# A change to a kernel

A Trainium2 kernel in Tile for eight cores. Each change is traced through the code before it is run; then its result is given, and at the end why.

## The inputs

From the reference program:

~~~python
kernel_name = 'mk_recurrent_d1_jaxref_r8_5aaa19'
_drawn_inputs = setup_float32
def setup_float32(seed: int=0):
    np.random.seed(seed)
    _w = jnp.asarray
    def _L0_attn_setup():
        import jax, jax.numpy as jnp
        import numpy as np
        KEY_DIM = 128
        SCALE = KEY_DIM ** (-0.5)
        key = jax.random.key(0)
        k1, k2, k3, k4 = jax.random.split(key, 4)
        B, S, E = (4, 256, 128)
        x = jax.random.normal(k1, (B, S, E), dtype=jnp.float32)
        WQ = jax.random.normal(k2, (KEY_DIM, E), dtype=jnp.float32) * E ** (-0.5)
        WK = jax.random.normal(k3, (KEY_DIM, E), dtype=jnp.float32) * E ** (-0.5)
        WV = jax.random.normal(k4, (KEY_DIM, E), dtype=jnp.float32) * E ** (-0.5)
        return {'x': x, 'WQ': WQ, 'WK': WK, 'WV': WV}
    _L0_attn_in = _L0_attn_setup()
    def _L0_ffn_setup():
        import jax, jax.numpy as jnp
        import numpy as np
        EPS = 1e-06
        N_EXPERTS = 8
        def _rms_norm(x, scale, eps=EPS):
            mean_sq = jnp.mean(x.astype(jnp.float32) ** 2, axis=-1, keepdims=True)
            s = scale.astype(jnp.float32) * jax.lax.rsqrt(mean_sq + eps)
            return x * s.astype(x.dtype)
        def _dist2(x, y):
            nx = jnp.sum(x ** 2, axis=-1)[..., :, None]
            ny = jnp.sum(y ** 2, axis=-1)[..., None, :]
            return nx + ny - 2.0 * (x @ y.T)
        key = jax.random.key(0)
        ks = jax.random.split(key, 5)
        dim, hidden, E = (128, 256, N_EXPERTS)
        x = jax.random.normal(ks[0], (4, 256, dim), dtype=jnp.float32)
        scale = jnp.ones((dim,), dtype=jnp.float32)
        centroids = jax.random.normal(ks[1], (E, dim), dtype=jnp.float32)
        up_w = jax.random.normal(ks[2], (E, dim, hidden * 2), dtype=jnp.float32) * dim ** (-0.5)
        down_w = jax.random.normal(ks[3], (E, hidden, dim), dtype=jnp.float32) * hidden ** (-0.5)
        return {'x': x, 'scale': scale, 'centroids': centroids, 'up_w': up_w, 'down_w': down_w}
    _L0_ffn_in = _L0_ffn_setup()
    _d = {'L0_attn_x': _L0_attn_in['x'], 'L0_attn_WQ': _L0_attn_in['WQ'], 'L0_attn_WK': _L0_attn_in['WK'], 'L0_attn_WV': _L0_attn_in['WV'], 'L0_ffn_scale': _L0_ffn_in['scale'], 'L0_ffn_centroids': _L0_ffn_in['centroids'], 'L0_ffn_up_w': _L0_ffn_in['up_w'], 'L0_ffn_down_w': _L0_ffn_in['down_w']}
    _x0 = _d['L0_attn_x']
    _d['L0_attn_x'] = jax.random.normal(jax.random.fold_in(jax.random.key(0), 1), (4, 512, 128), dtype=_x0.dtype)
    del _x0
    return _d
def setup_float32(seed=0):
    import zlib
    import numpy as np
    out = dict(_drawn_inputs(seed))
    spreads = {'L0_ffn_scale': (1.0, 0.2)}
    factors = {}
    for name, (base, spread) in spreads.items():
        noise = np.random.default_rng([zlib.crc32(name.encode()), seed]).standard_normal(out[name].shape)
        drawn = base * np.exp(spread * noise) if base else spread * noise
        out[name] = jnp.asarray(drawn.astype(out[name].dtype))
    for name, factor in factors.items():
        out[name] = (out[name] * factor).astype(out[name].dtype)
    return out
def setup_inputs():
    return {k: jnp.asarray(v).astype(jnp.bfloat16) for k, v in setup_float32(0).items()}
~~~

## The kernel

This version passes the check below.

~~~python
from contextlib import ExitStack
import concourse.bass as bass
import concourse.tile as tile
from concourse import mybir
from concourse.libnrt import PhysicalAddress
from concourse.replica_groups import get_dma_mask_from_physical
BF = mybir.dt.bfloat16
F32 = mybir.dt.float32
ALU = mybir.AluOpType
ACT = mybir.ActivationFunctionType
AX = mybir.AxisListType
NEG = -1.0e30
SCALE = 128.0 ** -0.5
def input_shard_spec():
    return {"L0_attn_x": (("core_a", "core_b"), None, None)}
def kernel(tc, ins, outs):
    nc = tc.nc
    x, out = ins["L0_attn_x"], outs[0]
    wq, wk, wv = ins["L0_attn_WQ"], ins["L0_attn_WK"], ins["L0_attn_WV"]
    scale, cent = ins["L0_ffn_scale"], ins["L0_ffn_centroids"]
    up, down = ins["L0_ffn_up_w"], ins["L0_ffn_down_w"]
    mm = nc.tensor.matmul
    dve, act, gp, pe = nc.vector, nc.scalar, nc.gpsimd, nc.tensor
    with ExitStack() as es:
        pool = es.enter_context(tc.sbuf_pool(name="sb", bufs=1))
        ps = es.enter_context(tc.psum_pool(name="ps", bufs=1))
        def sb(shape, dt, name):
            return pool.tile(shape, dt, name=name)
        def bank(tag, name, dt=F32):
            return ps.tile([128, 512 if dt == F32 else 1024], dt, name=name, tag=tag)
        def fl(ap):
            return ap.rearrange("p a b -> p (a b)")
        every = [sb([128, 8, 128], BF, f"every{i}") for i in range(2)]
        res = [sb([128, 128], BF, f"res{i}") for i in range(2)]
        with tc.manual_schedule():
            x_sb = sb([128, 4, 128], BF, "x_sb")
            cent_sb = sb([8, 128], BF, "cent_sb")
            sc_d = sb([128, 1], BF, "sc_d")
            wqk = sb([128, 2, 128], BF, "wqk")
            wv_sb = sb([128, 128], BF, "wv_sb")
            up_sb = sb([128, 8, 512], BF, "up_sb")
            dn_sb = sb([128, 8, 2, 128], BF, "dn_sb")
            nc.sync.dma_start(out=x_sb[:], in_=x.rearrange("b (p j) e -> p (b j) e", p=128))
            act.preload_act_table_set("natural_log_exp_and_others")
            act.dma_start(out=sc_d[:], in_=scale.rearrange("(d o) -> d o", o=1))
            nc.sync.dma_start(out=cent_sb[:], in_=cent[:, :])
            act.dma_start(out=wqk[:, 0, :], in_=wq[:, :])
            nc.sync.dma_start(out=wqk[:, 1, :], in_=wk[:, :])
            nc.sync.dma_start(out=up_sb[:, 0:4], in_=up[0:4].rearrange("e d h -> d e h"))
            nc.sync.dma_start(out=wv_sb[:], in_=wv[:, :])
            nc.sync.dma_start(out=up_sb[:, 4:8], in_=up[4:8].rearrange("e d h -> d e h"))
            nc.sync.dma_start(out=dn_sb[:], in_=down.rearrange("e (p k) d -> p e k d", k=2))
            one = sb([128, 128], BF, "one")
            dve.memset(one[:], 1.0)
            zero = sb([128, 128], BF, "zero")
            dve.memset(zero[:], 0.0)
            cneg = sb([128, 128], F32, "cneg")
            dve.memset(cneg[:], -1.0 / 128)
            hneg = sb([128, 128], F32, "hneg")
            dve.memset(hneg[:], -0.5)
            eps = sb([128, 2], F32, "eps")
            dve.memset(eps[:, 0:1], 1e-5)
            dve.memset(eps[:, 1:2], 1e-11)
            V = sb([128, 4, 129], BF, "V")
            dve.memset(V[:, :, 128:129], 1.0)
            vpar = dve.partition_id() % 2
            ident = sb([128, 128], BF, "ident")
            gp.affine_select(out=ident[:], in_=one[:], pattern=[[1, 128]], compare_op=ALU.is_equal, fill=0.0, base=0, channel_multiplier=-1)
            mS = sb([128, 3, 128], BF, "mS")
            mT = sb([128, 3, 128], BF, "mT")
            for k, op in ((0, ALU.is_gt), (1, ALU.is_ge)):
                gp.affine_select(out=mS[:, k], in_=zero[:], pattern=[[-1, 128]], compare_op=op, fill=NEG, base=0, channel_multiplier=1)
            cmat = sb([128, 128], F32, "cmat")
            gp.affine_select(out=cmat[:], in_=cneg[:], pattern=[[1, 128]], compare_op=ALU.not_equal, fill=1.0 - 1.0 / 128, base=0, channel_multiplier=-1)
            for k, op in ((0, ALU.is_gt), (1, ALU.is_ge)):
                gp.affine_select(out=mT[:, k], in_=zero[:], pattern=[[1, 128]], compare_op=op, fill=NEG, base=0, channel_multiplier=-1)
            scf = sb([128, 1], F32, "scf")
            gp.tensor_copy(scf[:], sc_d[:])
            own = lambda i: bass.ds(vpar + 2 * i, 1)
            xv = x_sb[:].rearrange("p (i q) d -> p i q d", q=2)
            warm_t = bank("P2", "warm")
            def warm(n, w=512):
                for _ in range(n):
                    mm(warm_t[:, 0:w].rearrange("p (a b) -> p a b", b=128), lhsT=one[:], rhs=one[:].rearrange("p (a b) -> p a b", a=1).broadcast_to([128, w // 128, 128]), start=True, stop=True)
            warm(4)
            S = [bank(f"S{i}", f"S{i}") for i in range(2)]
            def prefill(dst, pair, kinds):
                for n, kd in enumerate(kinds):
                    mm(dst[:, 128 * n:128 * n + 128], lhsT=ident[:], rhs=pair[:, kd, :], start=(n == 0), stop=False, skip_group_check=True)
            xl = sb([128, 4, 128], BF, "xl")
            st = sb([128, 4, 6], F32, "st")
            mv = sb([128, 4, 2], F32, "mv")
            dve.tensor_copy(mS[:, 2], mS[:, bass.ds(vpar, 1), :])
            dve.bn_stats(out=st[:, 0], in_=x_sb[:, own(0), :])
            dve.bn_stats(out=st[:, 1], in_=x_sb[:, own(1), :])
            dve.bn_aggr(out=mv[:, 0], in_=st[:, 0])
            dve.tensor_copy(xl[:, 0:2].rearrange("p i (q d) -> p i q d", q=1), xv[:, :, bass.ds(vpar, 1), :])
            dve.bn_aggr(out=mv[:, 1], in_=st[:, 1])
            prefill(S[0], mS, (1, 0, 2, 0))
            p_c = bank("P0", "p_c", BF)
            pe.transpose(p_c[:, 0:8], cent_sb[:], ident[0:8, 0:8])
            p_x = bank("P1", "p_x", BF)
            for i in range(2):
                pe.transpose(p_x[:, 128 * i:128 * i + 128], xl[:, i], ident[:])
            c2 = sb([128, 8], F32, "c2")
            dve.tensor_tensor(c2[:], p_c[:, 0:8], sc_d[:].broadcast_to([128, 8]), ALU.mult)
            dve.tensor_copy(xl[:, 2:4].rearrange("p i (q d) -> p i q d", q=1), xv[:, :, bass.ds(vpar * -1 + 1, 1), :])
            lnv = sb([128, 2, 4], F32, "lnv")
            rs = sb([128, 2, 4], F32, "rs")
            act.activation(lnv[:, 1, 0:2], mv[:, 0:2, 1], ACT.Ln, bias=eps[:, 1:2], scale=1.0 + 1e-6)
            act.activation(lnv[:, 0, 0:2], mv[:, 0:2, 1], ACT.Ln, bias=eps[:, 0:1])
            act.activation(rs[:, :, 0:2], lnv[:, :, 0:2], ACT.Exp, scale=-0.5)
            xoT = sb([128, 256], BF, "xoT")
            act.copy(xoT[:], p_x[:, 0:256])
            sq = sb([128, 8], F32, "sq")
            act.activation(sq[:], p_c[:, 0:8], ACT.Square)
            dve.bn_stats(out=st[:, 2], in_=xl[:, 2])
            p_m = bank("P2", "p_m")
            mm(p_m[:, 0:8], lhsT=cmat[:], rhs=c2[:], start=True, stop=True)
            p_a = bank("P4", "p_a")
            mm(p_a[:, 0:128], lhsT=wqk[:, 0], rhs=wqk[:, 1], start=True, stop=True)
            p_n = bank("P3", "p_n")
            mm(p_n[:, 0:8], lhsT=hneg[:], rhs=sq[:], start=True, stop=True)
            cT = sb([128, 2, 8], BF, "cT")
            dve.bn_stats(out=st[:, 3], in_=xl[:, 3])
            dve.tensor_copy(cT[:, 0], p_m[:, 0:8])
            for i in range(2, 4):
                dve.bn_aggr(out=mv[:, i], in_=st[:, i])
            dve.tensor_tensor(cT[:, 1], p_m[:, 0:8], cT[:, 0], ALU.subtract)
            cnb = sb([128, 8], F32, "cnb")
            act.copy(cnb[:], p_n[:, 0:8])
            act.activation(lnv[:, 0, 2:4], mv[:, 2:4, 1], ACT.Ln, bias=eps[:, 0:1])
            act.activation(rs[:, 0, 2:4], lnv[:, 0, 2:4], ACT.Exp, scale=-0.5)
            A = sb([128, 128], BF, "A")
            act.copy(A[:], p_a[:, 0:128])
            xn = sb([128, 4, 128], BF, "xn")
            def norm(j):
                dve.tensor_scalar(xn[:, j], xl[:, j], mv[:, j, 0:1], rs[:, 0, j:j + 1], ALU.subtract, ALU.mult)
            xr = sb([128, 2, 128], BF, "xr")
            for i in range(2):
                gp.tensor_scalar(xr[:, i], xl[:, i], mv[:, i, 0:1], rs[:, 1, i:i + 1], ALU.subtract, ALU.mult)
            p_l = bank("P5", "p_l")
            prefill(S[1], mS, (1, 1, 1, 2))
            for i in range(2):
                for k in range(2):
                    mm(p_l[:, 8 * i:8 * i + 8], lhsT=xoT[:, 128 * i:128 * i + 128], rhs=cT[:, k], start=(k == 0), stop=(k == 1))
            lg = sb([128, 2, 8], F32, "lg")
            lmax = sb([128, 2], F32, "lmax")
            oh = sb([128, 2, 8], BF, "oh")
            norm(0)
            for i in range(2):
                dve.scalar_tensor_tensor(lg[:, i], p_l[:, 8 * i:8 * i + 8], rs[:, 1, i:i + 1], cnb[:], ALU.mult, ALU.add)
            norm(1)
            dve.tensor_reduce(lmax[:], lg[:], AX.X, ALU.max)
            norm(2)
            for i in range(2):
                dve.tensor_scalar(oh[:, i], lg[:, i], lmax[:, i:i + 1], None, ALU.is_ge)
            norm(3)
            dve.tensor_copy(mT[:, 2], mT[:, bass.ds(vpar, 1), :])
            xnT = sb([128, 4, 128], BF, "xnT")
            xrT = sb([128, 2, 128], BF, "xrT")
            wvT = sb([128, 128], BF, "wvT")
            M = sb([128, 2, 8, 128], BF, "M")
            xre = sb([128, 2, 8, 128], BF, "xre")
            zT = sb([128, 256], BF, "zT")
            def mask_mm(pm, c0, i, e0, n):
                for k in range(n):
                    mm(pm[:, c0 + 128 * k:c0 + 128 * k + 128], lhsT=oh[:, i, e0 + k:e0 + k + 1].broadcast_to([128, 128]), rhs=ident[:], start=True, stop=True)
            def mask_copy(pm, c0, i, e0, n):
                act.copy(fl(M[:, i, e0:e0 + n]), pm[:, c0:c0 + 128 * n])
            def masked_in(i, e0, n):
                s_ = slice(e0, e0 + n)
                dve.tensor_tensor(xre[:, i, s_], xrT[:, i:i + 1].broadcast_to([128, n, 128]), M[:, i, s_], ALU.mult)
            p_w = bank("P1", "p_w", BF)
            pe.transpose(p_w[:, 0:128], wv_sb[:], ident[:])
            p_xn = bank("P0", "p_xn", BF)
            for j in range(2):
                pe.transpose(p_xn[:, 128 * j:128 * j + 128], xn[:, j], ident[:])
            p_r0 = bank("P2", "p_r0", BF)
            pe.transpose(p_r0[:, 0:128], xr[:, 0], ident[:])
            act.copy(fl(xnT[:, 0:2]), p_xn[:, 0:256])
            act.activation(xrT[:, 0], p_r0[:, 0:128], ACT.Copy, scale=scf[:])
            act.copy(wvT[:], p_w[:, 0:128])
            pma = bank("P3", "pma")
            pmb = bank("P4", "pmb")
            mask_mm(pma, 0, 0, 0, 2)
            mask_mm(pmb, 0, 0, 2, 2)
            p_z = bank("P5", "p_z")
            mm(p_z[:, 0:256], lhsT=A[:], rhs=fl(xnT[:, 0:2]), start=True, stop=True)
            mask_copy(pma, 0, 0, 0, 2)
            mask_copy(pmb, 0, 0, 2, 2)
            act.copy(zT[:], p_z[:, 0:256])
            masked_in(0, 0, 2)
            masked_in(0, 2, 2)
            p_xt = bank("P1", "p_xt", BF)
            for j in range(2, 4):
                pe.transpose(p_xt[:, 128 * j:128 * j + 128], xn[:, j], ident[:])
            act.copy(fl(xnT[:, 2:4]), p_xt[:, 256:512])
            pm = bank("P3", "pm1")
            mask_mm(pm, 0, 0, 4, 4)
            mask_copy(pm, 0, 0, 4, 4)
            masked_in(0, 4, 4)
            p_r1 = bank("P2", "p_r1", BF)
            pe.transpose(p_r1[:, 0:128], xr[:, 1], ident[:])
            act.activation(xrT[:, 1], p_r1[:, 0:128], ACT.Copy, scale=scf[:])
            ph = [None, None]
            def up_proj(i, h):
                for e in range(4 * h, 4 * h + 4):
                    for c in (2, 3, 0, 1):
                        v, k = divmod(c, 2)
                        mm(ph[i][:, 128 * c:128 * c + 128], lhsT=up_sb[:, e, 256 * v + k:256 * v + 256:2], rhs=xre[:, i, e], start=(e == 0 and c == 2), stop=(e == 7), skip_group_check=True)
            ph[0] = bank("P0", "h0")
            up_proj(0, 0)
            for i in range(2):
                mm(S[i][:], lhsT=zT[:, 128 * i:128 * i + 128], rhs=fl(xnT[:]), start=False, stop=True, skip_group_check=True)
            nmb = sb([128, 2], BF, "nmb")
            for i in range(2):
                dve.tensor_reduce(nmb[:, i:i + 1], S[i][:], AX.X, ALU.max, negate=True)
            for h, tag in ((0, "P4"), (1, "P1")):
                pm = bank(tag, f"pm{2 + h}")
                mask_mm(pm, 0, 1, 4 * h, 4)
                mask_copy(pm, 0, 1, 4 * h, 4)
                masked_in(1, 4 * h, 4)
            pT = sb([128, 4, 256], BF, "pT")
            T = [bank(("P2", "P3")[h], f"T{h}") for h in range(2)]
            for h in range(2):
                prefill(T[h], mT, ((1, 1, 0, 1), (2, 1, 0, 2))[h])
                for k in range(2):
                    mm(T[h][:, 256 * k:256 * k + 256], lhsT=xnT[:, 2 * h + k], rhs=zT[:], start=False, stop=False, skip_group_check=True)
            for h in range(2):
                for k in range(2):
                    for i in range(2):
                        c = 256 * k + 128 * i
                        mm(T[h][:, c:c + 128], lhsT=nmb[:, i:i + 1].broadcast_to([128, 128]), rhs=ident[:], start=False, stop=True, skip_group_check=True)
                act.activation(fl(pT[:, 2 * h:2 * h + 2]), T[h][:], ACT.Exp, scale=SCALE)
            act.preload_act_table(ACT.Silu)
            up_proj(0, 1)
            pv = bank("S0", "pv")
            for j in range(4):
                mm(pv[:, 128 * j:128 * j + 128], lhsT=xnT[:, j], rhs=wvT[:], start=True, stop=True)
            dve.tensor_copy(V[:, :, 0:128], pv[:].rearrange("p (a b) -> p a b", a=4))
            sg = sb([128, 2, 256], BF, "sg")
            ac = sb([128, 2, 2, 128], BF, "ac")
            ae = sb([128, 2, 8, 2, 128], BF, "ae")
            py = [None, None]
            g = sb([128, 2, 128], BF, "g")
            o_sb = sb([128, 2, 128], BF, "o_sb")
            rinv = sb([128, 2], F32, "rinv")
            def masked_act(eng, i, q):
                in0 = ac[:, i].rearrange("p (o k) t -> p o k t", o=1).broadcast_to([128, 2, 2, 128])
                in1 = M[:, i, 2 * q:2 * q + 2].rearrange("p e (o t) -> p e o t", o=1).broadcast_to([128, 2, 2, 128])
                eng.tensor_tensor(ae[:, i, 2 * q:2 * q + 2], in0, in1, ALU.mult)
            def activate(i):
                act.activation(sg[:, i], ph[i][:, 256:512], ACT.Silu)
                dve.tensor_tensor(fl(ac[:, i]), sg[:, i], ph[i][:, 0:256], ALU.mult)
                masked_act(gp, i, 3)
                for q in range(3):
                    masked_act(dve, i, q)
            def down_proj(i):
                mm(py[i][:, 0:128], lhsT=ident[:], rhs=xn[:, i], start=True, stop=False, skip_group_check=True)
                for e in range(8):
                    for k in range(2):
                        mm(py[i][:, 0:128], lhsT=ae[:, i, e, k], rhs=dn_sb[:, e, k], start=False, stop=(e == 7 and k == 1), skip_group_check=True)
            def attend(i):
                po = bank(("P4", "P1")[i], f"po{i}")
                for j in range(4):
                    mm(po[:, 0:129], lhsT=pT[:, j, 128 * i:128 * i + 128], rhs=V[:, j], start=(j == 0), stop=(j == 3))
                return po
            def attend_out(i, po):
                dve.reciprocal(rinv[:, i:i + 1], po[:, 128:129])
                act.activation(o_sb[:, i], po[:, 0:128], ACT.Copy, scale=rinv[:, i:i + 1])
            def finish(eng, i):
                act.activation(g[:, i], py[i][:, 0:128], ACT.Silu)
                eng.tensor_tensor(g[:, i], g[:, i], o_sb[:, i], ALU.mult)
                eng.tensor_tensor(res[i][:], g[:, i], xl[:, i], ALU.add)
            activate(0)
            ph[1] = bank("P5", "h1")
            up_proj(1, 0)
            po0 = attend(0)
            up_proj(1, 1)
            po1 = attend(1)
            py[0] = bank("S1", "py0")
            py[1] = bank("P0", "py1")
            activate(1)
            attend_out(0, po0)
            attend_out(1, po1)
            down_proj(0)
            finish(dve, 0)
            down_proj(1)
            finish(dve, 1)
        ov = out.rearrange("b (p i q) e -> i p b (q e)", p=128, i=2)
        with tc.collective(replica_groups=[list(range(8))], shared_outs=[t[:] for t in every], sems=2) as cc:
            for arm in tc.SwitchCoreId([mybir.EngineType.Pool, mybir.EngineType.SP], n=128):
                lgc = arm.logical
                base = lgc - lgc % 8
                r = lgc % 8
                k = int(arm)
                chip = range(k - k % 8, k - k % 8 + 8)
                dst = [q for q in chip if PhysicalAddress.from_phys(q).to_logical() == base][0]
                pa = PhysicalAddress.from_phys(dst)
                mask = get_dma_mask_from_physical(k, dst)
                n = sum(bin(get_dma_mask_from_physical(q, dst)).count("1") for q in chip)
                for i in range(2):
                    cc.remote_dma(every[i][:, r, :], res[i][:], remote_sem=cc.sems[i], pid=pa.pnc, routing_id=pa.rid, dma_engine_mask=mask)
                if r == 0:
                    for i in range(2):
                        cc.wait_inc(cc.sems[i], n, acquire=[every[i][:]])
                        nc.sync.dma_start(out=ov[i], in_=every[i][:].rearrange("p (b q) e -> p b (q e)", b=4))
~~~

## The check

Each version is built for the chip and then run in the instruction-level simulator with its race detector on. The run must end, and the outputs must be finite and agree with the reference within bounds. A version can fail by a data race, a semaphore race, a deadlock, NaN or inf, wrong values, a read of memory that it has not written, or a refusal by the build. The simulator fills memory that was never written with NaN and refuses most reads of bytes that still belong to an earlier tile. Tile gives a tile its slot at its first write; tiles of one tag take their slots in the order in which the code first writes them, while other ready work may be reordered; a deadlock over slots is found when the kernel is built.

## Change 1, to the kernel above

~~~diff
--- before.py
+++ after.py
@@ -84,9 +84,10 @@
                     mm(warm_t[:, 0:w].rearrange("p (a b) -> p a b", b=128), lhsT=one[:], rhs=one[:].rearrange("p (a b) -> p a b", a=1).broadcast_to([128, w // 128, 128]), start=True, stop=True)
             warm(4)
             S = [bank(f"S{i}", f"S{i}") for i in range(2)]
-            def prefill(dst, pair, kinds):
+            def prefill(dst, pair, kinds, n0=0):
                 for n, kd in enumerate(kinds):
-                    mm(dst[:, 128 * n:128 * n + 128], lhsT=ident[:], rhs=pair[:, kd, :], start=(n == 0), stop=False, skip_group_check=True)
+                    c = 128 * (n0 + n)
+                    mm(dst[:, c:c + 128], lhsT=ident[:], rhs=pair[:, kd, :], start=(c == 0), stop=False, skip_group_check=True)
             xl = sb([128, 4, 128], BF, "xl")
             st = sb([128, 4, 6], F32, "st")
             mv = sb([128, 4, 2], F32, "mv")
@@ -97,13 +98,17 @@
             dve.tensor_copy(xl[:, 0:2].rearrange("p i (q d) -> p i q d", q=1), xv[:, :, bass.ds(vpar, 1), :])
             dve.bn_aggr(out=mv[:, 1], in_=st[:, 1])
             prefill(S[0], mS, (1, 0, 2, 0))
+            warm(1, 256)
             p_c = bank("P0", "p_c", BF)
             pe.transpose(p_c[:, 0:8], cent_sb[:], ident[0:8, 0:8])
+            warm(1, 256)
             p_x = bank("P1", "p_x", BF)
             for i in range(2):
                 pe.transpose(p_x[:, 128 * i:128 * i + 128], xl[:, i], ident[:])
             c2 = sb([128, 8], F32, "c2")
             dve.tensor_tensor(c2[:], p_c[:, 0:8], sc_d[:].broadcast_to([128, 8]), ALU.mult)
+            sq = sb([128, 8], F32, "sq")
+            act.activation(sq[:], p_c[:, 0:8], ACT.Square)
             dve.tensor_copy(xl[:, 2:4].rearrange("p i (q d) -> p i q d", q=1), xv[:, :, bass.ds(vpar * -1 + 1, 1), :])
             lnv = sb([128, 2, 4], F32, "lnv")
             rs = sb([128, 2, 4], F32, "rs")
@@ -112,15 +117,13 @@
             act.activation(rs[:, :, 0:2], lnv[:, :, 0:2], ACT.Exp, scale=-0.5)
             xoT = sb([128, 256], BF, "xoT")
             act.copy(xoT[:], p_x[:, 0:256])
-            sq = sb([128, 8], F32, "sq")
-            act.activation(sq[:], p_c[:, 0:8], ACT.Square)
             dve.bn_stats(out=st[:, 2], in_=xl[:, 2])
-            p_m = bank("P2", "p_m")
+            p_m = bank("P5", "p_m")
             mm(p_m[:, 0:8], lhsT=cmat[:], rhs=c2[:], start=True, stop=True)
+            p_n = bank("P3", "p_n")
+            mm(p_n[:, 0:8], lhsT=hneg[:], rhs=sq[:], start=True, stop=True)
             p_a = bank("P4", "p_a")
             mm(p_a[:, 0:128], lhsT=wqk[:, 0], rhs=wqk[:, 1], start=True, stop=True)
-            p_n = bank("P3", "p_n")
-            mm(p_n[:, 0:8], lhsT=hneg[:], rhs=sq[:], start=True, stop=True)
             cT = sb([128, 2, 8], BF, "cT")
             dve.bn_stats(out=st[:, 3], in_=xl[:, 3])
             dve.tensor_copy(cT[:, 0], p_m[:, 0:8])
@@ -139,8 +142,8 @@
             xr = sb([128, 2, 128], BF, "xr")
             for i in range(2):
                 gp.tensor_scalar(xr[:, i], xl[:, i], mv[:, i, 0:1], rs[:, 1, i:i + 1], ALU.subtract, ALU.mult)
-            p_l = bank("P5", "p_l")
             prefill(S[1], mS, (1, 1, 1, 2))
+            p_l = bank("P2", "p_l")
             for i in range(2):
                 for k in range(2):
                     mm(p_l[:, 8 * i:8 * i + 8], lhsT=xoT[:, 128 * i:128 * i + 128], rhs=cT[:, k], start=(k == 0), stop=(k == 1))
@@ -150,12 +153,12 @@
             norm(0)
             for i in range(2):
                 dve.scalar_tensor_tensor(lg[:, i], p_l[:, 8 * i:8 * i + 8], rs[:, 1, i:i + 1], cnb[:], ALU.mult, ALU.add)
-            norm(1)
-            dve.tensor_reduce(lmax[:], lg[:], AX.X, ALU.max)
-            norm(2)
+            for i in range(2):
+                dve.tensor_reduce(lmax[:, i:i + 1], lg[:, i], AX.X, ALU.max)
             for i in range(2):
                 dve.tensor_scalar(oh[:, i], lg[:, i], lmax[:, i:i + 1], None, ALU.is_ge)
-            norm(3)
+            for j in range(1, 4):
+                norm(j)
             dve.tensor_copy(mT[:, 2], mT[:, bass.ds(vpar, 1), :])
             xnT = sb([128, 4, 128], BF, "xnT")
             xrT = sb([128, 2, 128], BF, "xrT")
@@ -163,130 +166,137 @@
             M = sb([128, 2, 8, 128], BF, "M")
             xre = sb([128, 2, 8, 128], BF, "xre")
             zT = sb([128, 256], BF, "zT")
-            def mask_mm(pm, c0, i, e0, n):
+            def mask_mm(pm, i, e0, n):
                 for k in range(n):
-                    mm(pm[:, c0 + 128 * k:c0 + 128 * k + 128], lhsT=oh[:, i, e0 + k:e0 + k + 1].broadcast_to([128, 128]), rhs=ident[:], start=True, stop=True)
-            def mask_copy(pm, c0, i, e0, n):
-                act.copy(fl(M[:, i, e0:e0 + n]), pm[:, c0:c0 + 128 * n])
+                    mm(pm[:, 128 * k:128 * k + 128], lhsT=oh[:, i, e0 + k:e0 + k + 1].broadcast_to([128, 128]), rhs=ident[:], start=True, stop=True)
+            def mask_copy(pm, i, e0, n):
+                act.copy(fl(M[:, i, e0:e0 + n]), pm[:, 0:128 * n])
             def masked_in(i, e0, n):
                 s_ = slice(e0, e0 + n)
                 dve.tensor_tensor(xre[:, i, s_], xrT[:, i:i + 1].broadcast_to([128, n, 128]), M[:, i, s_], ALU.mult)
+            warm(3, 128)
             p_w = bank("P1", "p_w", BF)
             pe.transpose(p_w[:, 0:128], wv_sb[:], ident[:])
+            p_r0 = bank("P5", "p_r0", BF)
+            pe.transpose(p_r0[:, 0:128], xr[:, 0], ident[:])
+            act.activation(xrT[:, 0], p_r0[:, 0:128], ACT.Copy, scale=scf[:])
+            pma = bank("P3", "pma")
+            pmb = bank("P4", "pmb")
+            mask_mm(pma, 0, 0, 2)
+            mask_mm(pmb, 0, 2, 2)
+            mask_copy(pma, 0, 0, 2)
+            mask_copy(pmb, 0, 2, 2)
             p_xn = bank("P0", "p_xn", BF)
             for j in range(2):
                 pe.transpose(p_xn[:, 128 * j:128 * j + 128], xn[:, j], ident[:])
-            p_r0 = bank("P2", "p_r0", BF)
-            pe.transpose(p_r0[:, 0:128], xr[:, 0], ident[:])
             act.copy(fl(xnT[:, 0:2]), p_xn[:, 0:256])
-            act.activation(xrT[:, 0], p_r0[:, 0:128], ACT.Copy, scale=scf[:])
+            pm1 = bank("P3", "pm1")
+            mask_mm(pm1, 0, 4, 4)
+            masked_in(0, 0, 2)
+            masked_in(0, 2, 2)
             act.copy(wvT[:], p_w[:, 0:128])
-            pma = bank("P3", "pma")
-            pmb = bank("P4", "pmb")
-            mask_mm(pma, 0, 0, 0, 2)
-            mask_mm(pmb, 0, 0, 2, 2)
             p_z = bank("P5", "p_z")
             mm(p_z[:, 0:256], lhsT=A[:], rhs=fl(xnT[:, 0:2]), start=True, stop=True)
-            mask_copy(pma, 0, 0, 0, 2)
-            mask_copy(pmb, 0, 0, 2, 2)
-            act.copy(zT[:], p_z[:, 0:256])
-            masked_in(0, 0, 2)
-            masked_in(0, 2, 2)
             p_xt = bank("P1", "p_xt", BF)
             for j in range(2, 4):
                 pe.transpose(p_xt[:, 128 * j:128 * j + 128], xn[:, j], ident[:])
+            mask_copy(pm1, 0, 4, 4)
+            act.copy(zT[:], p_z[:, 0:256])
             act.copy(fl(xnT[:, 2:4]), p_xt[:, 256:512])
-            pm = bank("P3", "pm1")
-            mask_mm(pm, 0, 0, 4, 4)
-            mask_copy(pm, 0, 0, 4, 4)
             masked_in(0, 4, 4)
+            ph = {}
+            def up_proj(i, k, e0):
+                for e in range(e0, e0 + 4):
+                    for v in (1, 0):
+                        mm(ph[i, k][:, 128 * v:128 * v + 128], lhsT=up_sb[:, e, 256 * v + k:256 * v + 256:2], rhs=xre[:, i, e], start=(e == 0 and v == 1), stop=(e == 7), skip_group_check=True)
+            ph[0, 0] = bank("P0", "h00")
+            up_proj(0, 0, 0)
+            pm2 = bank("P4", "pm2")
+            mask_mm(pm2, 1, 0, 4)
             p_r1 = bank("P2", "p_r1", BF)
             pe.transpose(p_r1[:, 0:128], xr[:, 1], ident[:])
             act.activation(xrT[:, 1], p_r1[:, 0:128], ACT.Copy, scale=scf[:])
-            ph = [None, None]
-            def up_proj(i, h):
-                for e in range(4 * h, 4 * h + 4):
-                    for c in (2, 3, 0, 1):
-                        v, k = divmod(c, 2)
-                        mm(ph[i][:, 128 * c:128 * c + 128], lhsT=up_sb[:, e, 256 * v + k:256 * v + 256:2], rhs=xre[:, i, e], start=(e == 0 and c == 2), stop=(e == 7), skip_group_check=True)
-            ph[0] = bank("P0", "h0")
-            up_proj(0, 0)
             for i in range(2):
                 mm(S[i][:], lhsT=zT[:, 128 * i:128 * i + 128], rhs=fl(xnT[:]), start=False, stop=True, skip_group_check=True)
             nmb = sb([128, 2], BF, "nmb")
             for i in range(2):
                 dve.tensor_reduce(nmb[:, i:i + 1], S[i][:], AX.X, ALU.max, negate=True)
-            for h, tag in ((0, "P4"), (1, "P1")):
-                pm = bank(tag, f"pm{2 + h}")
-                mask_mm(pm, 0, 1, 4 * h, 4)
-                mask_copy(pm, 0, 1, 4 * h, 4)
-                masked_in(1, 4 * h, 4)
-            pT = sb([128, 4, 256], BF, "pT")
-            T = [bank(("P2", "P3")[h], f"T{h}") for h in range(2)]
-            for h in range(2):
-                prefill(T[h], mT, ((1, 1, 0, 1), (2, 1, 0, 2))[h])
-                for k in range(2):
-                    mm(T[h][:, 256 * k:256 * k + 256], lhsT=xnT[:, 2 * h + k], rhs=zT[:], start=False, stop=False, skip_group_check=True)
-            for h in range(2):
-                for k in range(2):
-                    for i in range(2):
-                        c = 256 * k + 128 * i
-                        mm(T[h][:, c:c + 128], lhsT=nmb[:, i:i + 1].broadcast_to([128, 128]), rhs=ident[:], start=False, stop=True, skip_group_check=True)
-                act.activation(fl(pT[:, 2 * h:2 * h + 2]), T[h][:], ACT.Exp, scale=SCALE)
+            mask_copy(pm2, 1, 0, 4)
+            pm3 = bank("P1", "pm3")
+            mask_mm(pm3, 1, 4, 4)
+            mask_copy(pm3, 1, 4, 4)
+            ph[0, 1] = bank("P5", "h01")
+            up_proj(0, 1, 0)
+            masked_in(1, 0, 4)
+            masked_in(1, 4, 4)
+            pT = sb([128, 2, 4, 128], BF, "pT")
+            T = [bank(("P2", "P3")[i], f"T{i}") for i in range(2)]
+            for i in range(2):
+                prefill(T[i], mT, ((1, 0, 2, 0), (1, 1, 1, 2))[i])
+                for j in range(4):
+                    mm(T[i][:, 128 * j:128 * j + 128], lhsT=xnT[:, j], rhs=zT[:, 128 * i:128 * i + 128], start=False, stop=False, skip_group_check=True)
+            up_proj(0, 0, 4)
+            for i in range(2):
+                for j in range(4):
+                    mm(T[i][:, 128 * j:128 * j + 128], lhsT=nmb[:, i:i + 1].broadcast_to([128, 128]), rhs=ident[:], start=False, stop=True, skip_group_check=True)
+                act.activation(fl(pT[:, i]), T[i][:], ACT.Exp, scale=SCALE)
             act.preload_act_table(ACT.Silu)
-            up_proj(0, 1)
+            up_proj(0, 1, 4)
             pv = bank("S0", "pv")
             for j in range(4):
                 mm(pv[:, 128 * j:128 * j + 128], lhsT=xnT[:, j], rhs=wvT[:], start=True, stop=True)
             dve.tensor_copy(V[:, :, 0:128], pv[:].rearrange("p (a b) -> p a b", a=4))
-            sg = sb([128, 2, 256], BF, "sg")
+            sg = sb([128, 2, 2, 128], BF, "sg")
             ac = sb([128, 2, 2, 128], BF, "ac")
-            ae = sb([128, 2, 8, 2, 128], BF, "ae")
+            ae = sb([128, 2, 2, 8, 128], BF, "ae")
             py = [None, None]
             g = sb([128, 2, 128], BF, "g")
             o_sb = sb([128, 2, 128], BF, "o_sb")
             rinv = sb([128, 2], F32, "rinv")
-            def masked_act(eng, i, q):
-                in0 = ac[:, i].rearrange("p (o k) t -> p o k t", o=1).broadcast_to([128, 2, 2, 128])
-                in1 = M[:, i, 2 * q:2 * q + 2].rearrange("p e (o t) -> p e o t", o=1).broadcast_to([128, 2, 2, 128])
-                eng.tensor_tensor(ae[:, i, 2 * q:2 * q + 2], in0, in1, ALU.mult)
-            def activate(i):
-                act.activation(sg[:, i], ph[i][:, 256:512], ACT.Silu)
-                dve.tensor_tensor(fl(ac[:, i]), sg[:, i], ph[i][:, 0:256], ALU.mult)
-                masked_act(gp, i, 3)
-                for q in range(3):
-                    masked_act(dve, i, q)
-            def down_proj(i):
+            def masked_act(eng, i, k, e0, n):
+                eng.tensor_tensor(ae[:, i, k, e0:e0 + n], ac[:, i, k:k + 1].broadcast_to([128, n, 128]), M[:, i, e0:e0 + n], ALU.mult)
+            def activate(i, k):
+                act.activation(sg[:, i, k], ph[i, k][:, 128:256], ACT.Silu)
+                dve.tensor_tensor(ac[:, i, k], sg[:, i, k], ph[i, k][:, 0:128], ALU.mult)
+                masked_act(gp, i, k, 6, 2)
+                masked_act(dve, i, k, 0, 4)
+                masked_act(dve, i, k, 4, 2)
+            def skip_add(i):
                 mm(py[i][:, 0:128], lhsT=ident[:], rhs=xn[:, i], start=True, stop=False, skip_group_check=True)
+            def down_proj(i, k):
                 for e in range(8):
-                    for k in range(2):
-                        mm(py[i][:, 0:128], lhsT=ae[:, i, e, k], rhs=dn_sb[:, e, k], start=False, stop=(e == 7 and k == 1), skip_group_check=True)
-            def attend(i):
-                po = bank(("P4", "P1")[i], f"po{i}")
+                    mm(py[i][:, 0:128], lhsT=ae[:, i, k, e], rhs=dn_sb[:, e, k], start=False, stop=(e == 7 and k == 1), skip_group_check=True)
+            def attend(i, tag):
+                po = bank(tag, f"po{i}")
                 for j in range(4):
-                    mm(po[:, 0:129], lhsT=pT[:, j, 128 * i:128 * i + 128], rhs=V[:, j], start=(j == 0), stop=(j == 3))
-                return po
-            def attend_out(i, po):
+                    mm(po[:, 0:129], lhsT=pT[:, i, j], rhs=V[:, j], start=(j == 0), stop=(j == 3))
                 dve.reciprocal(rinv[:, i:i + 1], po[:, 128:129])
                 act.activation(o_sb[:, i], po[:, 0:128], ACT.Copy, scale=rinv[:, i:i + 1])
             def finish(eng, i):
                 act.activation(g[:, i], py[i][:, 0:128], ACT.Silu)
                 eng.tensor_tensor(g[:, i], g[:, i], o_sb[:, i], ALU.mult)
                 eng.tensor_tensor(res[i][:], g[:, i], xl[:, i], ALU.add)
-            activate(0)
-            ph[1] = bank("P5", "h1")
-            up_proj(1, 0)
-            po0 = attend(0)
-            up_proj(1, 1)
-            po1 = attend(1)
-            py[0] = bank("S1", "py0")
-            py[1] = bank("P0", "py1")
-            activate(1)
-            attend_out(0, po0)
-            attend_out(1, po1)
-            down_proj(0)
+            activate(0, 0)
+            ph[1, 0] = bank("P4", "h10")
+            up_proj(1, 0, 0)
+            up_proj(1, 0, 4)
+            activate(0, 1)
+            ph[1, 1] = bank("P1", "h11")
+            attend(0, "S1")
+            up_proj(1, 1, 0)
+            up_proj(1, 1, 4)
+            activate(1, 0)
+            attend(1, "S0")
+            py[0] = bank("P0", "py0")
+            skip_add(0)
+            down_proj(0, 0)
+            down_proj(0, 1)
             finish(dve, 0)
-            down_proj(1)
+            activate(1, 1)
+            py[1] = bank("P5", "py1")
+            skip_add(1)
+            down_proj(1, 0)
+            down_proj(1, 1)
             finish(dve, 1)
         ov = out.rearrange("b (p i q) e -> i p b (q e)", p=128, i=2)
         with tc.collective(replica_groups=[list(range(8))], shared_outs=[t[:] for t in every], sems=2) as cc:
~~~

### Trace

1. Hunks in order.
- `prefill` gains `n0=0`. The column is `c = 128 * (n0 + n)` and start is `c == 0`.
- Two `warm(1, 256)` calls are added, before `p_c` and before `p_x`. They write `warm_t` (tag P2).
- `sq` moves up behind `c2`.
- `p_m` moves from P2 to P5. `p_n` now comes before `p_a`.
- `p_l` moves from P5 to P2, after `prefill(S[1], ...)`.
- `lmax` is reduced per `i`. stays; `norm(1)` and `norm(2)` move behind `oh`.
- The mask helpers lose `c0`. `warm(3, 128)` is added before `p_w`. `p_r0` moves from P2 to P5.
- `ph` becomes four tiles: h00 P0, h01 P5, h10 P4, h11 P1. `up_proj` takes (i, k, e0).
- `T` is split by query block (P2, P3). `pT` becomes [128,2,4,128].
- `sg` and `ae` get new layouts. po0 is on S1, po1 on S0, py0 on P0 and py1 on P5.

2. `prefill`. No call passes `n0`, so c runs 0, 128, 256, 384 and start is true only at 0, which equals `n == 0`. The start matmul clears the bank's bits on the written quadrants, and the other three column blocks find clear bits and overwrite, the behaviour the Trainium skill's PSUM page gives for a matmul without `first_mm`.

3. Shapes of `warm`. With w=256 the output is [128,2,128] and the rhs broadcasts to [128,2,128]. With w=128 both are [128,1,128]. The operands are legal, and `warm_t` is never read.

4. Tag P2, first writes in code order: `warm_t` (`warm(4)`), `p_l`, `p_r1`, `T[0]`. Every tag has one slot (`bufs=1`). The accessors of `warm_t` are now `warm(4)`, two `warm(1, 256)` and `warm(3, 128)`. The first three lie before `p_l`. `warm(3, 128)` stands after `mm(p_l[:, 8 * i:8 * i + 8], ...)`, just before `p_w = bank("P1", "p_w", BF)`.
Question: can `p_l` get the slot? A tile's release depends on all of its accessors, so the slot comes free only after `warm(3, 128)`. Both `p_l`'s matmuls and `warm(3, 128)` run on TensorE. In written order, `p_l`'s first matmul waits for the release, the release waits for `warm(3, 128)`, and that call stands behind `p_l`'s matmul. This is a cycle over the slot.

5. Can reordering open the cycle? `warm(3, 128)` reads only `one` and writes only `warm_t`, so as data it is ready early. A free scheduler could lift it above `p_l`, since it is not the first write of a tile of the tag and shares no data with `p_l`. However, the whole P2 chain sits in `with tc.manual_schedule():`, whose name says that the written order is the schedule. How that block is implemented is not printed. If it keeps the order, the cycle stands. In the version before the change, `warm_t` had no access after `p_m`'s first write, so nothing there shows that a late access to an earlier tile of a tag is accepted.

6. Tag P5: `p_m` (read by both `cT` lines), `p_r0` (read by `xrT[:, 0]`), `p_z` (read by the `zT` copy), `h01` (read by `activate(0, 1)`), `py1`. Each last read is written ahead of the next first write, so this chain is open.

7. Other tags.
- P0: `p_c` is read by `c2` and `sq`, then come `p_xn`, `h00`, and `py0`, whose `skip_add(0)` follows `activate(0, 0)`.
- P1: `p_x`, `p_w` (the `wvT` copy precedes `p_xt`), `p_xt`, `pm3`, `h11`.
- P3: `p_n`, `pma`, `pm1`, `T[1]`. P4: `p_a`, `pmb`, `pm2`, `h10`.
- S1: `S[1]` is read by `nmb`, then po0. S0: `S[0]`, then `pv` (read into `V`), then po1.
P2 is the only chain with an access to an old tile written after its successor's first write.

8. Cross-engine order. The ScalarE queue is FIFO: `xrT[:, 0]`, copies of pma and pmb, `xnT` 0:2, `wvT`, pm1, `zT`, `xnT` 2:4. On TensorE the transposes and masks that feed these stand ahead of what waits for them. pm1 needs pma's copy, which ScalarE does before the `xnT` copy. `p_xt` needs `wvT`, and `p_w` was written earlier. No second cycle shows here.

9. Values, `T`. Before, `T[h]` at column 256k+128i used kinds (1,1,0,1) and (2,1,0,2). Collected by query block, i=0 over j=0..3 gives 1,0,2,0 and i=1 gives 1,1,1,2, which are the new tuples. `pT[:, i, j]` is keys by queries, as `attend` needs.

10. Values, experts. `up_proj` starts a bank at e=0, v=1. The v=0 block at e=0 overwrites on clear bits. The later call with e0=4 never starts a group, and e=7 stops it. Gate columns 128:256 pass through Silu and multiply columns 0:128. `ae[:, i, k, e]` meets `dn_sb[:, e, k]`: hidden index 2p+k on both sides. The py group starts in `skip_add`, takes 16 matmuls and stops at e=7, k=1.

11. Coverage and legality. `masked_act` writes experts 6..7 on gp, and 0..3 and 4..5 on dve, so all eight precede `down_proj`. gp touches only SBUF (`ac`, `M`, `ae`). `xre` parts 0:2, 2:4 and 4:8 are written before their readers. `norm(1)` precedes the `p_xn` transposes, and `lmax` columns 0 and 1 are both written before `oh`.

12. Weighing. The arithmetic, shapes and remaining tags hold together. The one fault is tag P2: `p_l` needs the slot of `warm_t` while `warm(3, 128)` still has to write `warm_t` behind it on the same engine. Under the written order this is certain, and a deadlock over slots would be reported at the build, before any value exists. What could rescue it is lifting `warm(3, 128)` ahead of `p_l`, which `manual_schedule` makes unlikely. The forecast is a deadlock.

Verdict before the run: it deadlocks (chance of passing: 25 in 100).

### Result

The version deadlocked.

~~~text
concourse.bass_interp.DeadlockException: Deadlock detected!
Tile p_l_226 (needed by I-227, InstMatmult from kernel.py::149) is waiting for a slot of tag 'P2' of pool 'ps' (bufs=1); all of that tag's slots are held by warm_160.
If the tiles on a line above must be live at the same time, raise bufs= for their tag or give some of them another tag.
Core 0, ins I-228, InstMatmult from kernel.py::149 deadlocked waiting for instruction I-227, InstMatmult from kernel.py::149 to start in instruction I-228
Core 0, ins I-229, InstMatmult from kernel.py::149 deadlocked waiting for instruction I-228, InstMatmult from kernel.py::149 to start in instruction I-229
Core 0, ins I-235, InstTensorScalarPtr from kernel.py::155 deadlocked waiting for instruction I-228, InstMatmult from kernel.py::149 to complete in instruction I-235
Core 0, ins I-235, InstTensorScalarPtr from kernel.py::155 deadlocked waiting for instruction I-230, InstMatmult from kernel.py::149 to complete in instruction I-235
Core 0, ins I-236, InstTensorScalarPtr from kernel.py::155 deadlocked waiting for instruction I-235, InstTensorScalarPtr from kernel.py::155 to start in instruction I-236
Core 0, ins I-237, InstTensorReduce from kernel.py::157 deadlocked waiting for instruction I-235, InstTensorScalarPtr from kernel.py::155 to complete in instruction I-237
Core 0, ins I-237, InstTensorReduce from kernel.py::157 deadlocked waiting for instruction
~~~

## Trying a fix

Step 4 found it: `warm_160` is `warm_t`, the holder of the single P2 slot, and `p_l_226` is wanted by I-227, while `warm(3, 128)` is written later. The late filler needs its own tile; P1, free between `p_x` and `p_w`, keeps its place.

~~~diff
--- before.py
+++ after.py
@@ -80,7 +80,7 @@
             xv = x_sb[:].rearrange("p (i q) d -> p i q d", q=2)
             warm_t = bank("P2", "warm")
-            def warm(n, w=512):
+            def warm(n, w=512, t=warm_t):
                 for _ in range(n):
-                    mm(warm_t[:, 0:w].rearrange("p (a b) -> p a b", b=128), lhsT=one[:], rhs=one[:].rearrange("p (a b) -> p a b", a=1).broadcast_to([128, w // 128, 128]), start=True, stop=True)
+                    mm(t[:, 0:w].rearrange("p (a b) -> p a b", b=128), lhsT=one[:], rhs=one[:].rearrange("p (a b) -> p a b", a=1).broadcast_to([128, w // 128, 128]), start=True, stop=True)
             warm(4)
             S = [bank(f"S{i}", f"S{i}") for i in range(2)]
@@ -175,5 +175,5 @@
                 s_ = slice(e0, e0 + n)
                 dve.tensor_tensor(xre[:, i, s_], xrT[:, i:i + 1].broadcast_to([128, n, 128]), M[:, i, s_], ALU.mult)
-            warm(3, 128)
+            warm(3, 128, bank("P1", "warm2"))
             p_w = bank("P1", "p_w", BF)
             pe.transpose(p_w[:, 0:128], wv_sb[:], ident[:])
~~~

The last access to `warm_t` is now the second `warm(1, 256)`, ahead of `p_l`, so P2 comes free. On P1 the order is `p_x`, `warm2`, `p_w`: the `xoT` copy, which `p_l` needs anyway, ends `p_x`, and `p_w` follows three matmuls of its own engine. The bank count stays eight. The remaining risk is a fault further on that the deadlock hid; the other tag chains and queue orders, recounted, show none. Chance of passing: 89 in 100.

The patched version passed the check.

The run confirms that P2 no longer deadlocks and that the deadlock hid no later fault that this check reports; the patched version was not run on a chip. The patch cures the fault and keeps all three late filler matmuls at their written place. In exchange `p_w` must now follow `warm2` on P1. Writing the filler into `p_m` on P5 should be another repair, since the `cT` lines read it earlier and `p_r0` comes later.

## Why change 1 failed

A tile gives its slot back only after all its accessors, a rule of Tile's release, and inside `with tc.manual_schedule():` each engine's written order was kept. Here the late access to the old tile stands behind its successor's first write on the same engine, TensorE, so it can never be reached. Before the change P2 passed from `warm_t` to `p_m`, and `warm(4)`, written ahead of `p_m`, was the only access to `warm_t`.

On a chip. The build stops while the instructions are being ordered, so no program exists and nothing reaches a chip.

The trace in hindsight. Steps 4 and 12 decided it, and both hold: the loop over P2's slot, and its report at the build. Step 5 left open whether reordering could lift the late warm matmuls, since the workings of `manual_schedule` are not printed; the result settles that they were not lifted.

To carry over. When a change adds an access to an old tile or moves a new tile onto its tag, with bufs=1 and a manual schedule, check that no access to the old tile has to wait for the new tile's first write, whether by standing behind it on the same engine or through a chain of other waits. Writing every such access ahead of that first write is the simple way to ensure it.
